# A change to a kernel

A Trainium2 kernel in raw Bass. Each change is traced through the code before it is run; then its result is given, and at the end why.

## The inputs

From the reference program:

~~~python
kernel_name = 'mk_macaron_d1_jaxref_r4_9c28f5'
_drawn_inputs = setup_inputs
def setup_inputs(seed: int=0):
    np.random.seed(seed)
    _w = jnp.asarray
    def _L0_attn_setup():
        import jax, jax.numpy as jnp
        import numpy as np
        E = 256
        HID = 256
        H = 16
        D = HID // H
        ROPE_BASE = 10000.0
        def _rope(t):
            S = t.shape[2]
            inv_freq = 1.0 / ROPE_BASE ** (jnp.arange(0, D, 2, dtype=jnp.float32) / D)
            ang = jnp.arange(S, dtype=jnp.float32)[:, None] * inv_freq[None, :]
            cos, sin = (jnp.cos(ang), jnp.sin(ang))
            t1, t2 = (t[..., 0::2], t[..., 1::2])
            r1 = t1 * cos - t2 * sin
            r2 = t1 * sin + t2 * cos
            return jnp.stack([r1, r2], axis=-1).reshape(t.shape).astype(t.dtype)
        key = jax.random.key(seed)
        ks = jax.random.split(key, 7)
        sc_in = 1.0 / np.sqrt(E)
        sc_hid = 1.0 / np.sqrt(HID)
        return {'x': jax.random.normal(ks[0], (2, 512, E), dtype=jnp.float32), 'Wq': jax.random.normal(ks[1], (HID, E), dtype=jnp.float32) * sc_in, 'Wk': jax.random.normal(ks[2], (HID, E), dtype=jnp.float32) * sc_in, 'Wv': jax.random.normal(ks[3], (HID, E), dtype=jnp.float32) * sc_in, 'bv': jax.random.normal(ks[4], (HID,), dtype=jnp.float32) * sc_in, 'Wo': jax.random.normal(ks[5], (E, HID), dtype=jnp.float32) * sc_hid, 'bo': jax.random.normal(ks[6], (E,), dtype=jnp.float32) * sc_hid}
    _L0_attn_in = _L0_attn_setup()
    def _L0_ffn_setup():
        import jax, jax.numpy as jnp
        import numpy as np
        import math
        BETA = 0.9
        THRESHOLD = 1.0
        NUM_STEPS = 5
        ALPHA = 2.0
        @jax.custom_vjp
        def spike_fn(u):
            return (u > 0).astype(u.dtype)
        def _spike_fwd(u):
            return (spike_fn(u), u)
        def _spike_bwd(u, g):
            s = jnp.pi / 2.0 * ALPHA * u
            return (g * (ALPHA / 2.0) / (1.0 + s * s),)
        spike_fn.defvjp(_spike_fwd, _spike_bwd)
        key = jax.random.key(seed)
        k1, k2, k3 = jax.random.split(key, 3)
        n_embd = 256
        x = jax.random.normal(k1, (4, 512, n_embd), dtype=jnp.float32)
        W_fc = jax.random.normal(k2, (4 * n_embd, n_embd), dtype=jnp.float32) / math.sqrt(n_embd)
        W_proj = jax.random.normal(k3, (n_embd, 4 * n_embd), dtype=jnp.float32) / math.sqrt(4 * n_embd)
        return {'x': x, 'W_fc': W_fc, 'W_proj': W_proj}
    _L0_ffn_in = _L0_ffn_setup()
    _d = {'L0_attn_x': _L0_attn_in['x'], 'L0_attn_Wq': _L0_attn_in['Wq'], 'L0_attn_Wk': _L0_attn_in['Wk'], 'L0_attn_Wv': _L0_attn_in['Wv'], 'L0_attn_bv': _L0_attn_in['bv'], 'L0_attn_Wo': _L0_attn_in['Wo'], 'L0_attn_bo': _L0_attn_in['bo'], 'L0_ffn_W_fc': _L0_ffn_in['W_fc'], 'L0_ffn_W_proj': _L0_ffn_in['W_proj']}
    _x0 = _d['L0_attn_x']
    _d['L0_attn_x'] = jax.random.normal(jax.random.fold_in(jax.random.key(seed), 1), (2, 2048, 256), dtype=_x0.dtype)
    del _x0
    return _d
def setup_inputs(seed=0):
    import zlib
    import numpy as np
    out = dict(_drawn_inputs(seed))
    spreads = {}
    factors = {}
    for name, (base, spread) in spreads.items():
        noise = np.random.default_rng([zlib.crc32(name.encode()), seed]).standard_normal(out[name].shape)
        drawn = base * np.exp(spread * noise) if base else spread * noise
        out[name] = jnp.asarray(drawn.astype(out[name].dtype))
    for name, factor in factors.items():
        out[name] = (out[name] * factor).astype(out[name].dtype)
    return out
~~~

## The kernel

This version passes the check below. Parts that the changes do not touch are left out, as marked.

~~~python
import numpy as np
import concourse.bass as bass
from concourse import mybir
from contextlib import ExitStack
F32 = mybir.dt.float32
F32R = mybir.dt.float32r
BF16 = mybir.dt.bfloat16
ALU = mybir.AluOpType
ACT = mybir.ActivationFunctionType
AX = mybir.AxisListType
P = 128
E = 256
EC = E // P
F = 1024
FC = F // P
B = 2
S = 2048
TOK = B * S
CH = 512
T = CH // P
NC = TOK // CH
H = 16
D = 16
G = 4
NG = H // G
EPS = 1e-5
BETA = 0.9
THRESHOLD = 1.0
STEPS = 5
HB = 4
LAG = 3
QS, KS = (0, 0, 1), (0, 1, 0)
NT = len(QS)
KR = NT * D
NEG = -3.0e38
def spikes_of(y):
    one, beta, y = np.float32(THRESHOLD), np.float32(BETA), np.float32(y)
    mem, n = np.float32(0.0), 0
    for _ in range(STEPS):
        mem = np.float32(np.float32(beta * mem) + y) - (one if mem > one else np.float32(0.0))
        n += int(mem > one)
    return n
def spike_levels():
    levels = []
    for k in range(1, STEPS + 1):
        low, high = (int(np.array(v, np.float32).view(np.int32)) for v in (0.0, 8.0 * THRESHOLD))
        while high - low > 1:
            mid = (low + high) // 2
            if spikes_of(np.array(mid, np.int32).view(np.float32)) >= k:
                high = mid
            else:
                low = mid
        levels.append(float(np.array(high, np.int32).view(np.float32)))
    return levels
LEVELS = spike_levels()
def ffn_phase(nc, first, src, dst, w, io, shared):
    tag = "a" if first else "c"
    with ExitStack() as ctx:
        def sb(name, shape, dt=F32):
            return ctx.enter_context(nc.sbuf_tensor(f"{name}_{tag}", shape, dt))
        def pb(name, shape, dt=F32):
            return ctx.enter_context(nc.psum_tensor(f"{name}_{tag}", shape, dt))
        def sem(name):
            return ctx.enter_context(nc.semaphore(f"{name}_{tag}"))
        PN = 3 * E if first else E
# ... lines 66 to 72 left out
        LN = 2 * T if first else T
# ... lines 74 to 104 left out
        else:
            names += ["a_in", "a_T", "a_hi", "a_evac", "o_done", "xb_done", "x2_done", "x2_out"]
        s = {n: sem(n) for n in names}
        passed_dve = sem("passed_dve")
        CONSTS = 16 * (1 if first else 2)
        def rows(ap, c):
            return ap[bass.ds(c * CH, CH), :].rearrange("(t p) e -> p t e", p=P)
        def wait(eng, name, value):
            if not isinstance(value, int) or value > 0:
                eng.wait_ge(s[name], value)
        def pipeline(body):
            for n in range(NC + (3 if first else 2)):
                body(n, lambda k: 0 <= n - k < NC)
        def columns(q):
            if not first:
                return 0, T
            return (0 if q <= NC - 1 else T), (2 * T if q >= 3 else T)
        def columns_before(q):
            return sum(hi - lo for lo, hi in map(columns, range(q)))
# ... lines 124 to 126 left out
            def load_weight(i):
                name, st, _, _ = split[i]
                sp.dma_start(st.rearrange("p (c n) -> p c n", n=w[name].shape[1]),
                             w[name].rearrange("(c p) n -> p c n", p=P)).then_inc(s["w_in_" + name], 16)
# ... lines 131 to 144 left out
            def load_x(c):
                wait(sp, "pre_norm" if first else "xb_done", c)
                sp.dma_start(xin[:, :, :], rows(src, c)).then_inc(s["x_in"], 16)
            def load_attn(c):
                wait(sp, "a_T", c)
                sp.dma_start(ain[:, :, :], rows(io["attn"], c)).then_inc(s["a_in"], 16)
            def load_rest(c):
                wait(sp, "sum_done", c)
                if not first:
                    wait(sp, "x2_out", 16 * (c + 1))
                sp.dma_start(xres[:, :, :], rows(src if first else io["x2"], c)).then_inc(s["res_in"], 16)
            def store_sum(c):
                wait(sp, "sum_done", c + 1)
                sp.dma_start(rows(dst, c), xsum[:, :, :]).then_inc(s["sum_out"], 16)
            def store_x2(c):
                wait(sp, "x2_done", c + 1)
                sp.dma_start(rows(io["x2"], c), x2[:, :, :]).then_inc(s["x2_out"], 16)
            def store_v(c):
                wait(sp, "v_evac", c + 1)
                sp.dma_start(rows(io["v"], c), v[:, :, :]).then_inc(s["v_out"], 16)
            def store_parts(c, x):
                wait(sp, "part_lo", 2 * c + x + 1)
                for a, tile in enumerate((qk_hi, qk_lo)):
                    for ab in range(2):
                        out = io["qkT"][a, x].rearrange("(h ab i) t -> ab h i t", h=H, ab=2)
                        sp.dma_start(out[ab, :, :, c * CH:(c + 1) * CH], tile[:, x, ab, :].bitcast(F32))\
                          .then_inc(s[f"qk_out{x}"], 16)
# ... lines 172 to 211 left out
            def std(q):
                lo, hi = columns(q)
                wait(act, "var", q + 1)
                act.activation(ln[:, 1, lo:hi], ln[:, 0, lo:hi], ACT.Sqrt).then_inc(s["std"], 1)
            def high(which, c, hi, bank=tps):
                wait(act, which + "_T", c + 1)
                if which == "mid":
                    wait(act, "proj_done", 3 * c)
                act.activation(hi[:, :, :], bank[:, :, :], ACT.Copy).then_inc(s[which + "_hi"], 1)
            def v_evac(c):
                wait(act, "proj_done", 3 * c + 3)
                wait(act, "v_out", 16 * c)
                act.activation(v[:, :, :], gps[:, :, :].rearrange("p g (t e) -> p (g t) e", e=E), ACT.Copy)\
                    .then_inc(s["v_evac"], 1)
            def part_high(c, x):
                wait(act, "rot_done", 4 * c + 2 * x + 2)
                wait(act, f"qk_out{x}", 64 * c)
                act.activation(qk_hi[:, x, :, :], rot[:, x, :, :], ACT.Copy).then_inc(s["part_hi"], 1)
# ... lines 230 to 278 left out
            def norm_stats(x, c0):
                for t in range(T):
                    dve.bn_stats(stats[:, c0 + t, :], x[:, t, :]).then_inc(s["stats"], 1)
            def norm_var(q):
                lo, hi = columns(q)
                wait(dve, "stats", columns_before(q + 1))
                dve.sem_inc(passed_dve, 1)
                for t in range(lo, hi):
                    dve.bn_aggr(mv[:, t, :], stats[:, t, :]).then_inc(s["aggr"], 1)
                wait(dve, "aggr", columns_before(q + 1))
                dve.tensor_scalar(ln[:, 0, lo:hi], mv[:, lo:hi, 1], EPS, None, ALU.add).then_inc(s["var"], 1)
# ... lines 290 to 302 left out
            def norm(which, c, q, x, o, c0):
                wait(dve, "rstd", q + 1)
                wait(dve, which + "_T", c)
                for t in range(T):
                    last = dve.tensor_scalar(o[:, t, :], x[:, t, :], mv[:, c0 + t, 0:1], ln[:, 3, c0 + t:c0 + t + 1],
                                             ALU.subtract, ALU.mult)
                last.then_inc(s[which + "_norm"], 1)
            def low(which, c, hi, lo, bank=tps):
                wait(dve, which + "_hi", c + 1)
                dve.tensor_tensor(lo[:, :, :], bank[:, :, :], hi[:, :, :].bitcast(F32), ALU.subtract)\
                   .then_inc(s[which + "_evac"], 1)
            def spikes(c, k):
                if k == 0:
                    wait(dve, "y_evac", c + 1)
                    wait(dve, "sum_done", c)
                    dve.tensor_scalar(count[:, :], y[:, :], LEVELS[0], None, ALU.is_ge).then_inc(s["spike"], 1)
                else:
                    wait(dve, "spike", STEPS * c + k)
                    dve.scalar_tensor_tensor(out=count[:, :], in0=y[:, :], scalar=LEVELS[k], in1=count[:, :],
                                             op0=ALU.is_ge, op1=ALU.add).then_inc(s["spike"], 1)
            def sum_(c):
                wait(dve, "spike", STEPS * (c + 1))
                wait(dve, "res_in", 16 * (c + 1))
                wait(dve, "sum_out", 16 * c)
                dve.scalar_tensor_tensor(out=xsum[:, :, :].rearrange("p t e -> p (t e)"), in0=count[:, :],
                                         scalar=0.5 / STEPS, in1=xres[:, :, :].rearrange("p t e -> p (t e)"),
                                         op0=ALU.mult, op1=ALU.add).then_inc(s["sum_done"], 1)
            def attn_sum(c):
                wait(dve, "o_done", c + 1)
                wait(dve, "xb_done", c + 1)
                wait(dve, "x2_out", 16 * c)
                dve.tensor_tensor(x2[:, :, :].rearrange("p t e -> p (t e)"), gps[:, :, :].rearrange("p g n -> p (g n)"),
                                  xb[:, :, :].rearrange("p t e -> p (t e)"), ALU.add).then_inc(s["x2_done"], 1)
                wait(dve, "x2_done", c + 1)
            def turn_pair(c, x):
                wait(dve, "proj_done", 3 * c + x + 1)
                wait(dve, "rot_done", 4 * c + 2 * x)
                if c == 0 and x == 0:
                    wait(dve, "table_in", 16)
                    wait(dve, "w_lo", 3)
                t0 = c * CH % S
                for m in range(2):
                    dve.tensor_tensor(turned[:, m], gps[:, :, :], table[:, m:m + 2, t0:t0 + CH], ALU.mult)\
                       .then_inc(s["turn_done"], 1)
# ... lines 347 to 382 left out
                            if has(-1) or has(2):
                                norm_var(it + 1)
                        if f == 0 and has(3):
                            turn_pair(it - 3, 0)
                        if f == 2 and (has(-1) or has(2)):
                            norm_scale(it + 1)
                    elif has(-1):
                        if f == 2:
                            norm_stats(x2, 0)
                            norm_var(it + 1)
                        if f == 4:
                            norm_scale(it + 1)
                            norm("pre", it + 1, it + 1, x2, xn, 0)
            def split_low(i):
                _, st, hi, lo = split[i]
                dve.wait_ge(s["w_hi"], i + 1)
                dve.tensor_tensor(lo[:, :, :].rearrange("p c n -> p (c n)"), st,
                                  hi[:, :, :].rearrange("p c n -> p (c n)").bitcast(F32), ALU.subtract)\
                   .then_inc(s["w_lo"], 1)
            if first:
                wait(dve, "x_in", 16)
                norm_stats(xin, 0)
                norm_var(0)
                split_low(0)
                norm_scale(0)
                norm("pre", 0, 0, xin, xn, 0)
            else:
                split_low(0)
                low("a", 0, mT_hi, mT_lo, gps)
                attn_sum(0)
                norm_stats(x2, 0)
                norm_var(0)
                norm_scale(0)
                norm("pre", 0, 0, x2, xn, 0)
                low("a", 1, mT_hi, mT_lo, gps)
            low("pre", 0, xT_hi, xT_lo)
            if first:
                split_low(1)
                split_low(2)
            pipeline(body)
        @block.gpsimd
        def _(pool):
            def rotate(c, x):
                n = 4 * c + 2 * x
                wait(pool, "turn_done", n + 2)
                wait(pool, "part_hi", 2 * (c - 1) + x + 1)
                wait(pool, "part_lo", 2 * (c - 1) + x + 1)
                for m, op in enumerate((ALU.subtract, ALU.add)):
                    pool.tensor_tensor(rot[:, x, m, :], turned[:, m, 0, :], turned[:, m, 1, :], op)\
                        .then_inc(s["rot_done"], 1)
                wait(pool, "part_hi", 2 * c + x + 1)
                wait(pool, "rot_done", n + 2)
                wait(pool, f"qk_out{x}", 64 * c)
                pool.tensor_tensor(qk_lo[:, x, :, :], rot[:, x, :, :], qk_hi[:, x, :, :].bitcast(F32), ALU.subtract)\
                    .then_inc(s["part_lo"], 1)
            def add_bias(c):
                wait(pool, "x_in", 16 * (c + 1))
                wait(pool, "x2_done", c)
                pool.tensor_tensor(xb[:, :, :], xin[:, :, :], bias[:, :].unsqueeze(1).broadcast_to([P, T, E]), ALU.add)\
                    .then_inc(s["xb_done"], 1)
            wait(pool, "const_in", CONSTS)
            if first:
                wait(pool, "w_lo", 3)
                for c in range(NC):
                    for x in range(2):
                        rotate(c, x)
            else:
                for c in range(NC):
                    add_bias(c)
        @block.tensor
        def _(pe):
            def up(it, f):
                n = it * FC + f
                if f == 0:
                    wait(pe, "pre_evac", it + 1)
                wait(pe, "relu_done", n - 1)
                for i, (wt, x, c) in enumerate([(a, b, c) for c in range(EC) for a, b in
                                                ((up_hi, xT_hi), (up_hi, xT_lo), (up_lo, xT_hi))]):
                    last = pe.matmul(ups[:, f % 2, :], wt[:, c, f * P:(f + 1) * P], x[:, c, :],
                                     start=(i == 0), stop=(i == 3 * EC - 1))
                last.then_inc(s["up_done"], 1)
            def down(it, f):
                if f == 0:
                    wait(pe, "y_evac", it)
                    if first and isinstance(it, int) and it == 0:
                        wait(pe, "w_lo", 2)
                wait(pe, "lo_done", it * FC + f + 1)
                for t in range(T):
                    for i, (wt, h) in enumerate(((down_hi, h_hi), (down_lo, h_hi), (down_hi, h_lo))):
                        last = pe.matmul(yps[:, t, :], h[:, f % HB, t * P:(t + 1) * P], wt[:, f, :],
                                         start=(f == 0 and i == 0 and t % 2 == 0), stop=(f == FC - 1 and i == 2),
                                         skip_group_check=True)
                last.then_inc(s["down_done"], 1)
            def turn(x, done, bank=tps):
                for t in range(T):
                    for c in range(EC):
                        last = pe.transpose(bank[:, c, t * P:(t + 1) * P], x[:, t, c * P:(c + 1) * P], ident[:, :])
                last.then_inc(s[done], 1)
            def project(out, t, c0, c1):
                for i, (wt, x, c) in enumerate([(a, b, c) for c in range(EC) for a, b in
                                                ((proj_hi, mT_hi), (proj_hi, mT_lo), (proj_lo, mT_hi))]):
                    last = pe.matmul(out, x[:, c, t * P:(t + 1) * P], wt[:, c, c0:c1],
                                     start=(i == 0), stop=(i == 3 * EC - 1))
                return last
            def project_pair(c, x):
                if x == 0:
                    wait(pe, "mid_evac", c + 1)
                    wait(pe, "v_evac", c)
                else:
                    wait(pe, "turn_done", 4 * c + 2)
                for ab in range(2):
                    n0 = (2 * x + ab) * P
                    for i, (wt, x_, k) in enumerate([(a, b, k) for k in range(EC) for a, b in
                                                     ((proj_hi, mT_hi), (proj_hi, mT_lo), (proj_lo, mT_hi))]):
                        last = pe.matmul(gps[:, ab, :], wt[:, k, n0:n0 + P], x_[:, k, :],
                                         start=(i == 0), stop=(i == 3 * EC - 1))
                last.then_inc(s["proj_done"], 1)
            def project_v(c):
                wait(pe, "turn_done", 4 * c + 4)
                for t in range(T):
                    last = project(gps[:, t // 2, (t % 2) * E:(t % 2 + 1) * E], t, 2 * E, 3 * E)
                last.then_inc(s["proj_done"], 1)
            def attn_turn(c):
                wait(pe, "a_in", 16 * (c + 1))
                wait(pe, "x2_done", c)
                turn(ain, "a_T", gps)
            def attn_out(c):
                wait(pe, "a_evac", c + 1)
                for t in range(T):
                    last = project(gps[:, t // 2, (t % 2) * E:(t % 2 + 1) * E], t, 0, E)
                last.then_inc(s["o_done"], 1)
            def body(it, has):
                for f in range(FC):
                    if f > 0 and has(0):
                        up(it, f)
                    if not first and f == 1 and has(-1):
                        attn_out(it + 1)
                    k = 0 if f >= LAG else 1
                    if has(k):
                        down(it - k, (f - LAG) % FC)
                    if first and f == 2 and has(3):
                        project_pair(it - 3, 1)
                    if first and f == 4 and has(3):
                        project_v(it - 3)
                    if first and f == 5 and has(2):
                        wait(pe, "mid_norm", it - 1)
                        turn(xm, "mid_T")
                    if first and f == 7 and has(2):
                        project_pair(it - 2, 0)
                    if f == 6 and has(-1):
                        if first and has(2):
                            wait(pe, "mid_evac", it - 1)
                        wait(pe, "pre_norm", it + 2)
                        turn(xn, "pre_T")
                    if f == 0 and has(0):
                        up(it, 0)
                    if not first and f == 5 and has(-2):
                        attn_turn(it + 2)
            wait(pe, "const_in", CONSTS)
            if not first:
                attn_turn(0)
                wait(pe, "w_lo", 1)
                attn_out(0)
                attn_turn(1)
            wait(pe, "pre_norm", 1)
            turn(xn, "pre_T")
            if first:
                wait(pe, "w_lo", 1)
            pipeline(body)
def attention_phase(nc, w, io):
    with ExitStack() as ctx:
        def sb(name, shape, dt=F32):
            return ctx.enter_context(nc.sbuf_tensor(name, shape, dt))
        def pb(name, shape, dt=F32):
            return ctx.enter_context(nc.psum_tensor(name, shape, dt))
        def sem(name):
            return ctx.enter_context(nc.semaphore(name))
        KB = S // P
        NJ = S // CH
        GROUPS = B * NG
        BLOCKS = NJ * (NJ + 1) * T // 2
        PBUF = 4
        MB = 3
        VW = 32
        HR = P // 2
        qT = [sb(f"qT{p}", [P, NJ, G // 2, CH], F32R) for p in range(2)]
        kT = [sb(f"kT{p}", [P, G // 2, S], F32R) for p in range(2)]
        v_in = [sb(f"v_in{p}", [P, KB, G * D]) for p in range(2)]
        v_w = [sb(f"v_w{p}", [P, KB, G, VW]) for p in range(2)]
        probs = sb("probs", [P, PBUF, G, CH])
        ident = sb("ident_b", [P, P])
        bias = sb("bias_b", [P, E])
        mask = sb("mask_b", [P, CH])
        masked = sb("masked", [P, MB, CH])
        maxes = sb("maxes", [P, 2, 2, G // 2, T, NJ])
        negmax = sb("negmax", [P, G * T])
        negparts = sb("negparts", [P, 2, G * T])
        shiftT = sb("shiftT", [2 * G * T, P])
        osum = sb("osum", [P, CH])
        denom = sb("denom", [P, T * G])
        att = sb("att", [P, T, G * D])
        s_ps = [pb(f"s_ps{p}", [P, 2, CH]) for p in range(2)]
        m_ps = pb("m_ps", [P, MB, CH])
        o_ps = pb("o_ps", [P, CH])
        const_in, mask_ok, bias_in, v_ones = (sem(n) for n in ("const_in_b", "mask_ok", "bias_in", "v_ones"))
        ones_ok = [sem(f"ones_ok{p}") for p in range(2)]
        qk_in = [sem(f"qk_in{p}") for p in range(2)]
        vs_in = [sem(f"vs_in{p}") for p in range(2)]
        v_ready, s_done, exp_done, diag_done, pv_done = (sem(n) for n in (
            "v_ready", "s_done", "exp_done", "diag_done", "pv_done"))
        max_done, max_read, neg_step, shift_in = (sem(n) for n in ("max_done", "max_read", "neg_step", "shift_in"))
        o_read, denom_done, att_out = (sem(n) for n in ("o_read", "denom_done", "att_out"))
        def block_no(n, j, b):
            return BLOCKS * n + 2 * j * (j + 1) + b
        def step_no(n, j):
            return NJ * n + j
        UNITS = [(j, t, hp, par, k, CH if k < j else P * (t + 1))
                 for j in range(NJ) for t in range(T) for hp in range(G // 2) for k in range(j + 1) for par in range(2)]
        MAX_FROM, MAX_TO, SUM = -20, 20, 3
        def place_units():
            cost = [u[5] + 110 for u in UNITS]
            room = []
            for s in range(MAX_FROM, MAX_TO):
                j, b = [(j, b) for j in range(NJ) for b in range(T * j + T)][s % BLOCKS]
                room.append(1 + T - max(0, b - T * j))
            slots, done, full, u = {}, 0, 0, 0
            for s, r in zip(range(MAX_FROM, MAX_TO), room):
                full += r * sum(cost) / sum(room)
                slots[s] = []
                while u < len(UNITS) and (done + cost[u] / 2 <= full):
                    slots[s].append(u)
                    done += cost[u]
                    u += 1
            assert u == len(UNITS)
            return slots
        def ring_order():
            unit_slots, order = place_units(), []
            for g in range(MAX_FROM, BLOCKS * GROUPS):
                for n in range(GROUPS):
                    order += [(g, ("unit", n, u)) for u in unit_slots.get(g - BLOCKS * n, [])]
                order += [(g, ("sums", n, j)) for n in range(GROUPS) for j in range(NJ) if block_no(n, j + 1, SUM) == g
                          or j == NJ - 1 and block_no(n + 1, 0, SUM) == g]
            order.append((BLOCKS * GROUPS, ("sums", GROUPS - 1, NJ - 1)))
            for n in range(GROUPS):
                for j in range(NJ):
                    last = max(i for i, (_, e) in enumerate(order) if e[0] == "unit" and e[1] == n and UNITS[e[2]][0] == j)
                    after = [i for i, (_, e) in enumerate(order) if i > last and e[0] == "unit"][:4]
                    at = after[-1] if after else last
                    order.insert(at + 1, (order[at][0], ("shift", n, j)))
            return order
        ORDER = ring_order()
        ITEM = {e: i for i, (_, e) in enumerate(ORDER)}
        ITEMS = {}
        for g, e in ORDER:
            ITEMS.setdefault(g, []).append(e)
        LAST_UNIT = {(e[1], UNITS[e[2]][0]): e for _, e in ORDER if e[0] == "unit"}
        TERMS = [(m, x, par) for m in range(NT) for x in range(2) for par in range(2)]
        LOADS, SHIFTS = 16 * NT * (2 + G) + 32, 16 * 4
        def wait(eng, sem, value):
            if value > 0:
                eng.wait_ge(sem, value)
        def place(n):
            return (n // NG) * S, n % NG
        def steps():
            return [(n, j) for n in range(GROUPS) for j in range(NJ)]
        block = ctx.enter_context(nc.Block())
        @block.sync
        def _(sp):
            def load(n, m, x, par):
                tok, group = place(n)
                p = n % 2
                rows = slice(HR * par + D * m, HR * par + D * (m + 1))
                heads = io["qkT"][(KS if x else QS)[m], x].rearrange("(g hp par d) t -> g par d hp t", g=NG, hp=G // 2, par=2)
                if x:
                    sp.dma_start(kT[p][rows, :, :].bitcast(F32), heads[group, par, :, :, tok:tok + S]).then_inc(qk_in[p], 16)
                else:
                    for hp in range(G // 2):
                        sp.dma_start(qT[p][rows, :, hp, :].bitcast(F32), heads[group, par, :, hp, tok:tok + S]
                                     .rearrange("d (j c) -> d j c", c=CH)).then_inc(qk_in[p], 16)
            def load_rest(n):
                tok, group = place(n)
                p = n % 2
                for par in range(2):
                    r0 = HR * par + KR
                    sp.dma_start(qT[p][r0:r0 + 2, :, :, :].bitcast(F32), qT[p][r0 + 2:r0 + 4, :, :, :].bitcast(F32))\
                      .then_inc(qk_in[p], 16)
                sp.dma_start(v_in[p][:, :, :], io["v"][tok:tok + S, group * G * D:(group + 1) * G * D]
                             .rearrange("(k p) n -> p k n", p=P)).then_inc(vs_in[p], 16)
            def shift(n, j):
                sp.wait_ge(max_read, ITEM["shift", n, j] + 1)
                for a in range(2):
                    for par in range(2):
                        row, c0 = HR * par + KR + a, G * T * a + G * T // 2 * par
                        out = qT[n % 2][row:row + 1, j, :, :].rearrange("o h (t q) -> o (h t) q", t=T)
                        sp.dma_start(out.bitcast(F32), shiftT[c0:c0 + G * T // 2, :]).then_inc(shift_in, 16)
            def store(n, j):
                tok, group = place(n)
                sp.wait_ge(max_read, ITEM["sums", n, j] + 1)
                sp.dma_start(io["attn"][tok + j * CH:tok + (j + 1) * CH, group * G * D:(group + 1) * G * D]
                             .rearrange("(t p) n -> p t n", p=P), att[:, :, :]).then_inc(att_out, 16)
            def moves(g):
                for what, n, j in ITEMS.get(g, []):
                    if what == "shift":
                        shift(n, j)
                    elif what == "sums":
                        store(n, j)
            sp.dma_start(ident[:, :], w["ident"]).then_inc(const_in, 16)
            sp.wait_ge(mask_ok, 1)
            sp.dma_start(mask[:, CH - P:CH], w["mask"]).then_inc(const_in, 16)
            sp.dma_start(bias[:, :], w["bv"].partition_broadcast(P)).then_inc(bias_in, 16)
            sp.wait_ge(ones_ok[0], 4)
            for term in TERMS:
                load(0, *term)
            load_rest(0)
            for g in range(MAX_FROM, 0):
                moves(g)
            sp.wait_ge(ones_ok[1], 4)
            for n in range(GROUPS):
                for x in range(BLOCKS):
                    if n + 1 < GROUPS:
                        if x == 0:
                            wait(sp, s_done, 2 * block_no(n, 0, 0))
                            wait(sp, v_ready, n)
                            load_rest(n + 1)
                        if x < len(TERMS):
                            load(n + 1, *TERMS[x])
                    moves(BLOCKS * n + x)
            moves(BLOCKS * GROUPS)
            sp.wait_ge(att_out, 16 * NJ * GROUPS)
        @block.gpsimd
        def _(pool):
            for par in range(2):
                pool.memset(qT[0][HR * par + HR // 2:HR * (par + 1), :, :, :].bitcast(F32), 0.0).then_inc(ones_ok[0], 1)
            for par in range(2):
                pool.memset(qT[1][HR * par + HR // 2:HR * (par + 1), :, :, :].bitcast(F32), 0.0).then_inc(ones_ok[1], 1)
            for par in range(2):
                pool.memset(kT[1][HR * par + HR // 2:HR * (par + 1), :, :].bitcast(F32), 1.0).then_inc(ones_ok[1], 1)
            pool.wait_ge(ones_ok[1], 4)
            for p in range(2):
                pool.memset(v_w[p][:, :, :, :], 0.0).then_inc(v_ones, 1)
                pool.wait_ge(v_ones, 2 * p + 1)
                pool.memset(v_w[p][:, :, :, D:D + 1], 1.0).then_inc(v_ones, 1)
                pool.wait_ge(v_ones, 2 * p + 2)
            def widen(n):
                _, group = place(n)
                pool.wait_ge(vs_in[n % 2], 16 * (n // 2 + 1))
                pool.tensor_tensor(v_w[n % 2][:, :, :, 0:D],
                                   v_in[n % 2][:, :, :].rearrange("p k (h d) -> p k h d", d=D),
                                   bias[:, group * G * D:(group + 1) * G * D].rearrange("p (h d) -> p h d", d=D).unsqueeze(1)
                                   .broadcast_to([P, KB, G, D]), ALU.add).then_inc(v_ready, 1)
            pool.wait_ge(bias_in, 16)
            widen(0)
            for n, j in steps():
                for a in range(T):
                    b = T * j + a
                    pool.wait_ge(exp_done, 2 * (block_no(n, j, b) + 1))
                    tile = probs[:, b % PBUF, :, P * a:P * (a + 1)]
                    pool.affine_select(out=tile, in_=tile, compare_op=ALU.is_ge, fill=0.0, base=0,
                                       pattern=[[0, G], [1, P]], channel_multiplier=-1).then_inc(diag_done, 1)
                if j == 1 and n + 1 < GROUPS:
                    widen(n + 1)
        @block.scalar
        def _(act):
            def read_sum(n, j):
                act.wait_ge(pv_done, block_no(n, j, T * j + T))
                if (n, j) != (0, 0):
                    act.wait_ge(max_done, ITEM["sums", (NJ * n + j - 1) // NJ, (j - 1) % NJ] + 1)
                act.activation(osum[:, :], o_ps[:, :], ACT.Copy).then_inc(o_read, 1)
            before = None
            for n, j in steps():
                for b in range(T * j + T):
                    off = max(0, b - T * j) * P
                    blk = block_no(n, j, b)
                    wait(act, pv_done, blk - PBUF + 1)
                    for hp in range(2):
                        act.wait_ge(s_done, 2 * blk + hp + 1)
                        act.activation(probs[:, b % PBUF, 2 * hp:2 * hp + 2, off:CH], s_ps[hp][:, :, off:CH], ACT.Exp,
                                       scale=D ** -0.5).then_inc(exp_done, 1)
                    if b == 1 and before:
                        read_sum(*before)
                before = (n, j)
            read_sum(*before)
        @block.vector
        def _(dve):
            def unit(e):
                j, t, hp, par, k, width = UNITS[e[2]]
                i = ITEM[e]
                dve.wait_ge(max_done, i + 1)
                out = maxes[:, j % 2, par, hp, t, k:k + 1]
                if k < j:
                    dve.tensor_reduce(out, m_ps[:, i % MB, 0:width], AX.X, ALU.max).then_inc(max_read, 1)
                else:
                    dve.tensor_tensor_reduce(masked[:, i % MB, 0:width], m_ps[:, i % MB, 0:width], mask[:, CH - width:CH], 1.0, NEG,
                                             ALU.add, ALU.max, out).then_inc(max_read, 1)
            def negate(n, j, k):
                t = step_no(n, j)
                if k == 0:
                    dve.wait_ge(max_read, ITEM[LAST_UNIT[n, j]] + 1)
                    dve.tensor_reduce(negmax[:, :], maxes[:, j % 2, :, :, :, 0:j + 1].rearrange("p a h t k -> p (a h t) k"), AX.X,
                                      ALU.max, negate=True).then_inc(neg_step, 1)
                elif k == 1:
                    dve.wait_ge(neg_step, 3 * t + 1)
                    if t:
                        dve.wait_ge(max_done, ITEM["shift", (t - 1) // NJ, (t - 1) % NJ] + 1)
                    dve.tensor_copy(negparts[:, 0, :].bitcast(F32R), negmax[:, :]).then_inc(neg_step, 1)
                else:
                    dve.wait_ge(neg_step, 3 * t + 2)
                    dve.tensor_tensor(negparts[:, 1, :].bitcast(F32R), negmax[:, :], negparts[:, 0, :], ALU.subtract)\
                       .then_inc(neg_step, 1)
            def shift_out(e):
                i = ITEM[e]
                dve.wait_ge(max_done, i + 1)
                wait(dve, shift_in, SHIFTS * step_no(e[1], e[2]))
                dve.tensor_copy(shiftT[:, :], m_ps[0:2 * G * T, i % MB, 0:P]).then_inc(max_read, 1)
            def normalise(e):
                t, i = step_no(e[1], e[2]), ITEM[e]
                dve.wait_ge(max_done, i + 1)
                if e[1] == GROUPS - 1 and e[2] == NJ - 1:
                    dve.wait_ge(max_read, i)
                sums = m_ps[:, i % MB, :].rearrange("p (g w) -> p g w", w=VW)
                dve.reciprocal(denom[:, :].unsqueeze(2), sums[:, :, D:D + 1]).then_inc(denom_done, 1)
                dve.wait_ge(denom_done, t + 1)
                wait(dve, att_out, 16 * t)
                dve.tensor_tensor(att[:, :, :].rearrange("p t (h d) -> p (t h) d", d=D), sums[:, :, 0:D],
                                  denom[:, :].unsqueeze(2).broadcast_to([P, T * G, D]), ALU.mult)\
                   .then_inc(max_read, 1)
            for par in range(2):
                dve.memset(kT[0][HR * par + HR // 2:HR * (par + 1), :, :].bitcast(F32), 1.0).then_inc(ones_ok[0], 1)
            dve.memset(mask[:, :], 0.0).then_inc(mask_ok, 1)
            dve.wait_ge(const_in, 32)
            pending = []
            for g in range(MAX_FROM, BLOCKS * GROUPS + 1):
                for e in ITEMS.get(g, []):
                    if e[0] == "unit":
                        unit(e)
                        if LAST_UNIT[e[1], UNITS[e[2]][0]] == e:
                            pending += [(e[1], UNITS[e[2]][0], k) for k in range(3)]
                    elif e[0] == "shift":
                        while pending:
                            negate(*pending.pop(0))
                        shift_out(e)
                    else:
                        normalise(e)
                    if pending:
                        negate(*pending.pop(0))
        @block.tensor
        def _(pe):
            def free_bank(i):
                wait(pe, max_read, i - MB + 1)
            def unit(e):
                n = e[1]
                j, t, hp, par, k, width = UNITS[e[2]]
                i = ITEM[e]
                if e[2] == 0:
                    pe.wait_ge(qk_in[n % 2], LOADS * (n // 2 + 1))
                free_bank(i)
                r0 = HR * par
                pe.matmul(m_ps[:, i % MB, 0:width], qT[n % 2][r0:r0 + HR, j, hp, t * P:(t + 1) * P],
                          kT[n % 2][r0:r0 + HR, hp, k * CH:k * CH + width], start=True, stop=True).then_inc(max_done, 1)
            def turn_shift(e):
                i = ITEM[e]
                free_bank(i)
                pe.wait_ge(neg_step, 3 * step_no(e[1], e[2]) + 3)
                pe.transpose(m_ps[0:2 * G * T, i % MB, 0:P], negparts[:, :, :].rearrange("p a c -> p (a c)"), ident[:, :])\
                  .then_inc(max_done, 1)
            def turn_sums(e):
                i = ITEM[e]
                free_bank(i)
                pe.wait_ge(o_read, step_no(e[1], e[2]) + 1)
                for t in range(T):
                    mm = pe.transpose(m_ps[:, i % MB, t * P:(t + 1) * P], osum[:, t * P:(t + 1) * P], ident[:, :])
                mm.then_inc(max_done, 1)
            def scores(n, j, b, hp):
                off = max(0, b - T * j) * P
                if b == 0 and hp == 0:
                    pe.wait_ge(shift_in, SHIFTS * (step_no(n, j) + 1))
                wait(pe, exp_done, 2 * block_no(n, j, b) + hp - 1)
                for par in range(2):
                    r0 = HR * par
                    mm = pe.matmul(s_ps[hp][:, par, off:CH], kT[n % 2][r0:r0 + HR, hp, b * P:(b + 1) * P],
                                   qT[n % 2][r0:r0 + HR, j, hp, off:CH], start=True, stop=True)
                mm.then_inc(s_done, 1)
            def products(n, j, b):
                off = max(0, b - T * j) * P
                blk = block_no(n, j, b)
                if b == 0:
                    wait(pe, o_read, step_no(n, j))
                    if j == 0:
                        pe.wait_ge(v_ready, n + 1)
                if b < T * j:
                    pe.wait_ge(exp_done, 2 * (blk + 1))
                else:
                    pe.wait_ge(diag_done, T * step_no(n, j) + b - T * j + 1)
                for h in range(G):
                    mm = pe.matmul(o_ps[VW * h:VW * (h + 1), off:CH], v_w[n % 2][:, b, h, :],
                                   probs[:, b % PBUF, h, off:CH], start=(b == 0), stop=(b == T * j + T - 1))
                mm.then_inc(pv_done, 1)
            def ring(items):
                for e in items:
                    if e[0] == "unit":
                        unit(e)
                    elif e[0] == "shift":
                        turn_shift(e)
                    else:
                        turn_sums(e)
            pe.wait_ge(const_in, 32)
            for g in range(MAX_FROM, 0):
                ring(ITEMS.get(g, []))
            slots = [(n, j, b) for n, j in steps() for b in range(T * j + T)]
            for g, (n, j, b) in enumerate(slots):
                items = ITEMS.get(g, [])
                units = sum(e[0] == "unit" for e in items)
                q = [units * quarter // 4 for quarter in range(4)]
                ring(items[:q[1]])
                scores(n, j, b, 0)
                ring(items[q[1]:q[2]])
                scores(n, j, b, 1)
                ring(items[q[2]:q[3]])
                if g >= 2:
                    products(*slots[g - 2])
                ring(items[q[3]:])
            for slot in slots[-2:]:
                products(*slot)
            ring(ITEMS[BLOCKS * GROUPS])
def build(nc, x, w, out):
    x1 = nc.dram_tensor("x1", (TOK, E), F32, kind="Internal").ap()
    v = nc.dram_tensor("v_tok", (TOK, E), F32, kind="Internal").ap()
    qkT = nc.dram_tensor("qkT_parts", (2, 2, E, TOK), F32, kind="Internal").ap()
    attn = nc.dram_tensor("attn_tok", (TOK, E), F32, kind="Internal").ap()
    x2 = nc.dram_tensor("x2_tok", (TOK, E), F32, kind="Internal").ap()
    with ExitStack() as ctx:
        shared = [ctx.enter_context(nc.sbuf_tensor(name, shape, F32R)) for name, shape in
                  (("up_hi", [P, EC, F]), ("up_lo", [P, EC, F]), ("down_hi", [P, FC, E]), ("down_lo", [P, FC, E]))]
        ffn_phase(nc, True, x, x1, w, {"v": v, "qkT": qkT}, shared)
        attention_phase(nc, w, {"v": v, "qkT": qkT, "attn": attn})
        ffn_phase(nc, False, x1, out, w, {"attn": attn, "x2": x2}, shared)
def kernel(L0_attn_x, L0_attn_Wq, L0_attn_Wk, L0_attn_Wv, L0_attn_bv, L0_attn_Wo, L0_attn_bo, L0_ffn_W_fc,
           L0_ffn_W_proj):
    import numpy as np
    import concourse.bacc as bacc
    from concourse.bass_utils import run_bass_kernel_spmd
    f32 = np.float32
    inv = (f32(1.0) / f32(10000.0) ** (np.arange(0, D, 2, dtype=f32) / f32(D))).astype(f32)
    angle = np.arange(S, dtype=f32)[:, None] * inv[None, :]
    def table(t):
        return np.tile(t.astype(f32).T, (H, 1))
    def halves(wt):
        m = np.asarray(wt).T.reshape(E, H, D // 2, 2)
        return [m[:, :, :, 0].reshape(E, -1), m[:, :, :, 1].reshape(E, -1)]
    arrays = {
        "x": np.asarray(L0_attn_x).reshape(TOK, E),
        "up": np.asarray(L0_ffn_W_fc).T,
        "down": np.asarray(L0_ffn_W_proj).T,
        "qkv": np.concatenate(halves(L0_attn_Wq) + halves(L0_attn_Wk) + [np.asarray(L0_attn_Wv).T], axis=1),
        "o": np.asarray(L0_attn_Wo).T,
        "bv": np.asarray(L0_attn_bv),
        "bo": np.asarray(L0_attn_bo),
        "rot": np.stack([table(np.cos(angle)), table(np.sin(angle)), table(np.cos(angle))], axis=1),
        "ident": np.eye(P, dtype=f32),
        "mask": np.triu(np.full((P, P), NEG, dtype=f32), k=1),
    }
    arrays = {k: np.ascontiguousarray(a) for k, a in arrays.items()}
    nc = bacc.Bacc("TRN2", target_bir_lowering=False, num_devices=1)
    w = {k: nc.dram_tensor(f"in_{k}", a.shape, F32, kind="ExternalInput").ap() for k, a in arrays.items()}
    out = nc.dram_tensor("out", (TOK, E), F32, kind="ExternalOutput").ap()
    build(nc, w["x"], w, out)
    r = run_bass_kernel_spmd(nc, [{f"in_{k}": a for k, a in arrays.items()}], core_ids=[0])
    return r.results[0]["out"].reshape(B, S, E)
~~~

## The check

Each version is built for the chip and then run in the instruction-level simulator with its race detector on. The run must end, and the outputs must be finite and agree with the reference within bounds. A version can fail by a data race, a semaphore race, a deadlock, NaN or inf, wrong values, a read of memory that it has not written, or a refusal by the build. The simulator fills memory that was never written with NaN and refuses most reads of bytes that still belong to an earlier tile.

## Change 1, to the kernel above

~~~diff
--- before.py
+++ after.py
@@ -580,7 +580,7 @@
         shiftT = sb("shiftT", [2 * G * T, P])
         osum = sb("osum", [P, CH])
         denom = sb("denom", [P, T * G])
-        att = sb("att", [P, T, G * D])
+        att = sb("att", [P, 2, T, G * D])
         s_ps = [pb(f"s_ps{p}", [P, 2, CH]) for p in range(2)]
         m_ps = pb("m_ps", [P, MB, CH])
         o_ps = pb("o_ps", [P, CH])
@@ -591,7 +591,8 @@
         v_ready, s_done, exp_done, diag_done, pv_done = (sem(n) for n in (
             "v_ready", "s_done", "exp_done", "diag_done", "pv_done"))
         max_done, max_read, neg_step, shift_in = (sem(n) for n in ("max_done", "max_read", "neg_step", "shift_in"))
-        o_read, denom_done, att_out = (sem(n) for n in ("o_read", "denom_done", "att_out"))
+        o_read, denom_done = sem("o_read"), sem("denom_done")
+        att_out = [sem(f"att_out{p}") for p in range(2)]
         def block_no(n, j, b):
             return BLOCKS * n + 2 * j * (j + 1) + b
         def step_no(n, j):
@@ -679,7 +680,7 @@
                 tok, group = place(n)
                 sp.wait_ge(max_read, ITEM["sums", n, j] + 1)
                 sp.dma_start(io["attn"][tok + j * CH:tok + (j + 1) * CH, group * G * D:(group + 1) * G * D]
-                             .rearrange("(t p) n -> p t n", p=P), att[:, :, :]).then_inc(att_out, 16)
+                             .rearrange("(t p) n -> p t n", p=P), att[:, j % 2, :, :]).then_inc(att_out[j % 2], 16)
             def moves(g):
                 for what, n, j in ITEMS.get(g, []):
                     if what == "shift":
@@ -708,7 +709,8 @@
                             load(n + 1, *TERMS[x])
                     moves(BLOCKS * n + x)
             moves(BLOCKS * GROUPS)
-            sp.wait_ge(att_out, 16 * NJ * GROUPS)
+            for p in range(2):
+                sp.wait_ge(att_out[p], 16 * NJ * GROUPS // 2)
         @block.gpsimd
         def _(pool):
             for par in range(2):
@@ -802,8 +804,8 @@
                 sums = m_ps[:, i % MB, :].rearrange("p (g w) -> p g w", w=VW)
                 dve.reciprocal(denom[:, :].unsqueeze(2), sums[:, :, D:D + 1]).then_inc(denom_done, 1)
                 dve.wait_ge(denom_done, t + 1)
-                wait(dve, att_out, 16 * t)
-                dve.tensor_tensor(att[:, :, :].rearrange("p t (h d) -> p (t h) d", d=D), sums[:, :, 0:D],
+                wait(dve, att_out[t % 2], 16 * (t // 2))
+                dve.tensor_tensor(att[:, e[2] % 2, :, :].rearrange("p t (h d) -> p (t h) d", d=D), sums[:, :, 0:D],
                                   denom[:, :].unsqueeze(2).broadcast_to([P, T * G, D]), ALU.mult)\
                    .then_inc(max_read, 1)
             for par in range(2):
~~~

### Trace

1. The diff, hunk by hunk.
- Hunk 1: `att` grows from `[P, T, G * D]` to `[P, 2, T, G * D]`, that is [128, 2, 4, 64] fp32.
- Hunk 2: the semaphore `att_out` becomes two, `att_out0` and `att_out1`.
- Hunk 3: `store` reads `att[:, j % 2, :, :]` and increments `att_out[j % 2]` by 16.
- Hunk 4: the final wait of the sync queue becomes one wait per semaphore, at `16 * NJ * GROUPS // 2`.
- Hunk 5: `normalise` waits for `att_out[t % 2]` at `16 * (t // 2)` and writes `att[:, e[2] % 2, :, :]`.

2. Constants. NJ = 2048 / 512 = 4, T = 4, NG = 4, GROUPS = 8, MB = 3, and `t = NJ * n + j` runs from 0 to 31. Do `t % 2` and `j % 2` name the same slot? NJ is even, so t % 2 = j % 2 for every n. In `normalise`, `e[2]` is j. Writer, waiter and store therefore agree on slot and semaphore.

3. Space. `att` goes from 1024 to 2048 bytes per partition. Is the attention phase near its limit? In KiB per partition: `qT` 2 × 16 = 32, `kT` 2 × 16 = 32, `v_in` 2 × 4 = 8, `v_w` 2 × 8 = 16, `probs` 32, `ident` 0.5, `bias` 1, `mask` 2, `masked` 6, `shiftT` 0.5, `osum` 2, `att` 2, the small tiles under 1, and `shared` 4 × 8 = 32. The sum is about 167. The Trainium skill, SBUF — State Buffer, gives about 208 KiB usable per partition on trn2, which leaves some 40 KiB. PSUM is untouched. One semaphore is added to about twenty in this phase, against the 256 on the core, of which some are reserved.

4. The DVE overwrite against the store that reads the slot. The old wait `16 * t` covered the store of step t−1. The new one must cover the store of step t−2, the last reader of slot t % 2.
- t = 0: slot 0, value 0, skipped by `if value > 0`. No earlier reader exists.
- t = 1: slot 1, value 0, skipped. First use of slot 1.
- t = 2: `att_out0` ≥ 16, the store of step 0.
- t = 3: `att_out1` ≥ 16, the store of step 1.
- t = 4 (n = 1, j = 0): `att_out0` ≥ 32, stores 0 and 2.
- t = 17: `att_out1` ≥ 128, the eight stores 1, 3, …, 15.
- t = 31: `att_out1` ≥ 240, the fifteen stores 1, …, 29.
In each case the value is 16 times the number of earlier stores from that slot.

5. Can a different DMA fill such a count? The Trainium skill, DMA: Bandwidth & Descriptors, warns that two DMAs in flight on one semaphore can let a wait pass early, and asks for one semaphore per in-flight slot. Store t is issued after `sp.wait_ge(max_read, ITEM["sums", n, j] + 1)`, so after the multiply of step t. That multiply is itself issued after the wait for all earlier stores on the same semaphore. At most one store per semaphore is in flight, and 16·(t // 2) is reachable only by the full completion of store t−2. Stores t−1 and t may overlap, but on different semaphores, from different slots, into different rows or column groups of `io["attn"]`.

6. First read of each slot. The store of step t reads `att[:, j % 2]`; the multiply of the same step writes that whole slot, 4 × 64 elements, and carries `.then_inc(max_read, 1)`. Each item of `ORDER` gives `max_read` exactly one increment on the DVE (`unit`, `shift_out`, `normalise`), so the value `ITEM + 1` is reached by that multiply. Nothing unwritten is stored.

7. Operand shapes. `att[:, s, :, :]` is [128, 4, 64] with t step 64 elements. The rearrange `p t (h d) -> p (t h) d` merges t (step 64) with h (step 16, count 4): 4 × 16 = 64, so it merges to [128, 16, 16], matching `sums[:, :, 0:D]`. Slot 1 starts at byte 1024 of the row, aligned for fp32. The DMA source is a contiguous 256-element run per partition, and its later dims stay inside the row.

8. What else did the old wait order? With `16 * t`, the multiply of step t was ordered behind store t−1, hence behind the multiply of step t−1. The accesses that could lean on that chain are these.
- `denom`: `reciprocal` of step t writes `denom`, which the multiply of step t−1 reads. The reciprocal stands before the `att_out` wait, so that wait for step t never ordered it. What orders it is `dve.wait_ge(max_done, i + 1)`: `turn_sums` runs `free_bank(i)`, waiting for `max_read` ≥ i − 2, which covers every item up to i − 3. Are consecutive sums items three apart? They sit at blocks 7, 15, 27 and 43 of group 0, then 40 further per group. Units for group n fill blocks 40n − 20 to 40n + 19, so with groups overlapping end to end the gaps 7–15, 15–27, 27–43 and 43–47 hold many of the 160 units per group. For n = 7 the sums are at 287, 295, 307 and 320; units end at block 299, so only the last pair lacks items between. There `dve.wait_ge(max_read, i)` covers it directly.
- The multiply reads `denom` after `dve.wait_ge(denom_done, t + 1)`, unchanged.
- The write-after-write on a slot is ordered by multiply t−2, `max_read`, store t−2, `att_out`, multiply t.
- `m_ps` banks are still released through `max_read`, and `osum` through `max_done`; neither used `att_out`.

9. The end of the phase. `16 * NJ * GROUPS // 2` evaluates left to right: 512 // 2 = 256. Each semaphore receives 16 stores (two values of j, eight groups), 16 × 16 = 256. The condition `j == NJ - 1 and block_no(n + 1, 0, SUM) == g` names the same g as `block_no(n, 4, SUM)` = 40n + 43, so each sums item appears once; the last is appended at g = 320. Both waits are met exactly, after all 32 stores land, so `io["attn"]` is complete before the sync queue leaves the block.

10. Deadlock. Every DVE wait now asks for store t−2, which the sync queue issues before store t−1, the store formerly required. The waits are weaker, so no new cycle forms. The DVE running earlier only raises its semaphores sooner, `max_read`, `neg_step` and `denom_done`, and all waits on them are `wait_ge` with fixed counts.

11. Weighing. No fault was found on any schedule. The riskiest new access is the multiply overwriting a slot while a store is in flight; `wait(dve, att_out[t % 2], 16 * (t // 2))` closes it, because t % 2 = j % 2 and only store t−2 can complete that count. The arithmetic is unchanged. The lines left out belong to `ffn_phase`, which the diff does not alter. The version should pass.

Verdict before the run: it passes the check (chance of passing: 96 in 100).

### Result

The version passed the check. It also gave the right result on a Trainium2 chip.

## Why change 1 passed

A near version failed with a semaphore race:

~~~text
SemaphoreRace: DVE (I-6754) waits for semaphore $167 att_out >= 32, which can be met by SP (I-3831) (incremented it to 32) and also by SP (I-3843) (incremented it to 48): on hardware the wait may pass after either.
~~~

From that version to this one:

~~~diff
--- before.py
+++ after.py
@@ -592,5 +592,6 @@
             "v_ready", "s_done", "exp_done", "diag_done", "pv_done"))
         max_done, max_read, neg_step, shift_in = (sem(n) for n in ("max_done", "max_read", "neg_step", "shift_in"))
-        o_read, denom_done, att_out = (sem(n) for n in ("o_read", "denom_done", "att_out"))
+        o_read, denom_done = sem("o_read"), sem("denom_done")
+        att_out = [sem(f"att_out{p}") for p in range(2)]
         def block_no(n, j, b):
             return BLOCKS * n + 2 * j * (j + 1) + b
@@ -680,5 +681,5 @@
                 sp.wait_ge(max_read, ITEM["sums", n, j] + 1)
                 sp.dma_start(io["attn"][tok + j * CH:tok + (j + 1) * CH, group * G * D:(group + 1) * G * D]
-                             .rearrange("(t p) n -> p t n", p=P), att[:, j % 2, :, :]).then_inc(att_out, 16)
+                             .rearrange("(t p) n -> p t n", p=P), att[:, j % 2, :, :]).then_inc(att_out[j % 2], 16)
             def moves(g):
                 for what, n, j in ITEMS.get(g, []):
@@ -709,5 +710,6 @@
                     moves(BLOCKS * n + x)
             moves(BLOCKS * GROUPS)
-            sp.wait_ge(att_out, 16 * NJ * GROUPS)
+            for p in range(2):
+                sp.wait_ge(att_out[p], 16 * NJ * GROUPS // 2)
         @block.gpsimd
         def _(pool):
@@ -803,5 +805,5 @@
                 dve.reciprocal(denom[:, :].unsqueeze(2), sums[:, :, D:D + 1]).then_inc(denom_done, 1)
                 dve.wait_ge(denom_done, t + 1)
-                wait(dve, att_out, 16 * (t - 1))
+                wait(dve, att_out[t % 2], 16 * (t // 2))
                 dve.tensor_tensor(att[:, e[2] % 2, :, :].rearrange("p t (h d) -> p (t h) d", d=D), sums[:, :, 0:D],
                                   denom[:, :].unsqueeze(2).broadcast_to([P, T * G, D]), ALU.mult)\
~~~

The exposed access is the multiply in `normalise` that overwrites `att[:, e[2] % 2, :, :]` while a store may still be reading that slot. With two slots, the stores of steps t−2 and t−1 can be in flight together. The deciding rule comes from the Trainium skill, DMA: Bandwidth & Descriptors: DMAs in flight on one semaphore can fill each other's count, and the page asks for one semaphore per in-flight slot.

`.then_inc(att_out[j % 2], 16)` and `wait(dve, att_out[t % 2], 16 * (t // 2))` keep that rule. NJ = 4 is even, so t % 2 = j % 2. A store is issued only after its own multiply, which waited for every earlier store on that semaphore, so only store t−2 can complete the count.

The near version kept one `att_out` and waited `16 * (t - 1)`. The value 32 is t = 3, which needs stores 0 and 1. Store 2 waits only on its multiply, which waited for 16, so it can overlap store 1. I-3831 and I-3843 are likely those two stores. On a chip slot 1 could then be overwritten before store 1 has read it (not run). In the single-slot kernel, `16 * t` allowed only one store in flight.

The trace in hindsight. The forecast was right. Steps 4 and 5 decided it: the count 16·(t // 2) equals the earlier stores from the same slot, and one store at most is in flight per semaphore. Step 5 named the hazard that the near version's message reports. Step 3's "about twenty in this phase" is a rounded count. Before the change the phase holds 22 semaphores (4 + 6 + 5 + 4 + 3), and the change makes 23. The passing run supports step 8, that the order on `denom` did not depend on the old wait. No step rested on left-out lines.

To carry over. When a buffer that a DMA stores from is split into slots and the overwrite wait is relaxed to an older store, check that each slot has its own completion semaphore, or that waits order the stores that share one. Check also that writer, waiter and store compute the same slot index and that every increment the wait does not count is ordered after the wait or after the increments it counts.
